# A change to a kernel

A Trainium2 kernel in Tile. Each change is traced through the code before it is run; then its result is given, and at the end why.

## The inputs

From the reference program:

~~~python
kernel_name = 'mk_hybrid_d4_jaxref_r8_e2a317'
~~~

The reference program's inputs, by name, type and shape:

~~~text
L0_attn_a_x: float32 [4, 512, 128]
L0_attn_a_rms1_w: float32 [128]
L0_attn_a_rms2_w: float32 [128]
L0_attn_a_in_proj_w: float32 [512, 128]
L0_attn_a_conv_w: float32 [256, 4]
L0_attn_a_conv_b: float32 [256]
L0_attn_a_x_proj_w: float32 [40, 256]
L0_attn_a_dt_proj_w: float32 [256, 8]
L0_attn_a_dt_proj_b: float32 [256]
L0_attn_a_A_log: float32 [256, 16]
L0_attn_a_D_skip: float32 [256]
L0_attn_a_out_proj_w: float32 [128, 256]
L0_attn_a_fc1_w: float32 [256, 128]
L0_attn_a_fc1_b: float32 [256]
L0_attn_a_fc2_w: float32 [256, 256]
L0_attn_a_fc2_b: float32 [256]
L0_attn_a_fc3_w: float32 [128, 256]
L0_attn_a_fc3_b: float32 [128]
L0_attn_b_Wq: float32 [128, 128]
L0_attn_b_bq: float32 [128]
L0_attn_b_Wk: float32 [128, 128]
L0_attn_b_bk: float32 [128]
L0_attn_b_Wv: float32 [128, 128]
L0_attn_b_bv: float32 [128]
L0_attn_b_Wo: float32 [128, 128]
L0_attn_b_bo: float32 [128]
L0_ffn_weight: float32 [128, 128]
L0_ffn_alpha: float32 [1]
L0_ffn_bias: float32 [128]
L1_attn_a_Wq: float32 [128, 128]
L1_attn_a_Wk: float32 [128, 128]
L1_attn_a_Wv: float32 [128, 128]
L1_attn_a_Wo: float32 [128, 128]
L1_attn_a_bo: float32 [128]
L1_attn_b_Wq: float32 [16, 128, 64]
L1_attn_b_Wk: float32 [16, 128, 64]
L1_attn_b_Wv: float32 [16, 128, 64]
L1_attn_b_Wp: float32 [1024, 128]
L1_attn_b_bp: float32 [128]
L1_ffn_k0: bool [256, 512]
L1_ffn_k1: bool [512, 512]
L1_ffn_k2: bool [512, 128]
L1_ffn_s0: float32 []
L1_ffn_s1: float32 []
L1_ffn_s2: float32 []
L2_attn_a_WQ: float32 [128, 128]
L2_attn_a_WK: float32 [128, 128]
L2_attn_a_WV: float32 [128, 128]
L2_attn_b_Wq: float32 [128, 128]
L2_attn_b_bq: float32 [128]
L2_attn_b_Wk: float32 [128, 128]
L2_attn_b_bk: float32 [128]
L2_attn_b_Wv: float32 [128, 128]
L2_attn_b_bv: float32 [128]
L2_attn_b_Wo: float32 [128, 128]
L2_attn_b_bo: float32 [128]
L2_ffn_gate_w: float32 [128, 8]
L2_ffn_gate_b: float32 [8]
L2_ffn_w1: float32 [8, 128, 512]
L2_ffn_b1: float32 [8, 512]
L2_ffn_w2: float32 [8, 512, 128]
L2_ffn_b2: float32 [8, 128]
L3_attn_a_norm_w: float32 [128]
L3_attn_a_norm_b: float32 [128]
L3_attn_a_W_in: float32 [128, 512]
L3_attn_a_conv_w: float32 [256, 4]
L3_attn_a_conv_b: float32 [256]
L3_attn_a_x_proj_w: float32 [256, 33]
L3_attn_a_dt_w: float32 [256]
L3_attn_a_dt_b: float32 [256]
L3_attn_a_A_log: float32 [256, 16]
L3_attn_a_D: float32 [256]
L3_attn_a_W_out: float32 [256, 128]
L3_attn_b_Wq: float32 [128, 128]
L3_attn_b_bq: float32 [128]
L3_attn_b_Wk: float32 [128, 128]
L3_attn_b_bk: float32 [128]
L3_attn_b_Wv: float32 [128, 128]
L3_attn_b_bv: float32 [128]
L3_attn_b_W1: float32 [128, 128]
L3_attn_b_b1: float32 [128]
L3_attn_b_W2: float32 [128, 16]
L3_attn_b_b2: float32 [16]
L3_ffn_w_gate: int32 [384, 128]
L3_ffn_w_up: int32 [384, 128]
L3_ffn_w_down: int32 [128, 384]
~~~

## The kernel

This version passes the check below. Parts that the changes do not touch are left out, as marked.

~~~python
from contextlib import ExitStack
import heapq
import numpy as np
import concourse.bass as bass
import concourse.tile as tile
from concourse import mybir
from concourse._compat import with_exitstack
F32 = mybir.dt.float32
F32R = mybir.dt.float32r
BF16 = mybir.dt.bfloat16
I32 = mybir.dt.int32
U8 = mybir.dt.uint8
AF = mybir.ActivationFunctionType
ALU = mybir.AluOpType
AX = mybir.AxisListType
P = 128
NB = 4
T = 512
NC = 4
BIG = 1.0e30
SLOT = T + 4
ORDER = (
# ... lines 23 to 35 stand in the diff
    "L0a_p": (
        ("xp", 512), ("u", 256), ("out", 256), ("fc2", 512), ("fc3", 256), ("fb3", 128), ("vec", 6), ("A", 32),
        ("rms", 2), ("fb", 4), ("xd", 16), ("dtw", 256), ("rsel", 128),
    ),
    "L0f": (("w", 128), ("bias", 128), ("alpha", 1)),
    "L0b_s": (("q", 512), ("k", 512), ("v", 128)),
    "L0b_p": (("qb", 4), ("kb", 4), ("vb", 128), ("o", 128), ("ob", 128), ("smask", 6)),
    "L1a_s": (("q", 128), ("k", 128), ("v", 128)),
    "L1a_p": (("o", 128), ("ob", 128), ("tri", 128), ("lower", 128), ("bmask", 512), ("hmask", 16)),
    "L1b_s": (("q", 1024), ("k", 1024), ("v", 1024)),
    "L1b_p": (("o", 1024), ("ob", 128), ("k2", 8), ("ones", 32)),
# ... lines 47 to 52 left out
    "L3a_p": (
        ("xp", 512), ("u", 256), ("out", 256), ("xd", 256), ("vec", 8), ("A", 32), ("nrm", 2), ("rsel", 128),
# ... lines 55 to 60 left out
    at, n = {}, 0
# ... lines 62 to 64 left out
        at[f] = n
        n += w
    return at, n
def cut(c):
    return slice(c * P, c * P + P)
class Wide:
    def __init__(self, tiles):
        self.tiles = tiles
# ... lines 73 to 77 left out
class Net:
    def __init__(self, ctx, tc, a):
        self.tc, self.nc, self.a = tc, tc.nc, a
        self.n, self.turn, self.layer = 0, {}, None
        def pool(name, bufs, **kw):
            return ctx.enter_context(tc.tile_pool(name=name, bufs=bufs, **kw))
        self.cp, self.sm = pool("cp", 1), pool("sm", 4)
        self.pp = pool("pp", 1, space=bass.MemoryType.PSUM)
# ... lines 86 to 103 left out
    def f(self, tag, bufs=2, dt=F32, cols=T):
        return self.wk.tile([P, cols], dt, tag=tag, name=self.nm(tag), bufs=bufs)[:]
    def fr(self, tag, bufs=2, cols=T):
        return self.f(tag, bufs, F32R, cols)
    def f4(self, tag, bufs=2):
        return self.f(tag, bufs).rearrange("p (c i) -> p c i", c=NC)
    def g(self, dt=F32, cols=T):
        n = self.nm("w")
        return self.wp.tile([P, cols], dt, tag=n, name=n, bufs=1)[:]
    def stage(self, dt=F32, cols=T):
        return self.cp.tile([P, T], dt, tag="stage", name=self.nm("stage"), bufs=3)[:, :cols]
    def small(self, shape, tag, dt=F32, bufs=3):
        return self.sm.tile(list(shape), dt, tag=tag, name=self.nm(tag), bufs=bufs)
    def psum(self, use="acc", shape=None):
        i = self.turn[self.layer, use] = self.turn.get((self.layer, use), -1) + 1
        turns = TURNS.get(self.layer, USES)[use]
        tag = turns[i % len(turns)]
        t = self.pp.tile([P, T], F32, tag=tag, name=self.nm(tag), bufs=BANKS[tag])
        if shape is None:
            return t[:]
        n = int(np.prod(shape))
        names = "abcd"[:len(shape)]
        return t[:, :n].rearrange(f"p ({' '.join(names)}) -> p {' '.join(names)}", **dict(zip(names, shape)))
# ... lines 127 to 148 left out
        at, _ = place(PACKS[name])
# ... lines 150 to 157 left out
        tiles = []
# ... lines 159 to 163 left out
    def wsplit(self, name, scale=None):
        hi, lo = [], []
        for s in self.blocks(name):
            if scale is not None:
                scale(s)
# ... lines 169 to 176 left out
    def acc(self, out, pairs):
# ... lines 178 to 194 left out
    def rsqrt(self, v, eps, n=NC):
# ... lines 196 to 199 left out
        t = self.small((P, n), f"rt{n}")
        nc.vector.tensor_scalar(y[:].bitcast(I32), ve[:].bitcast(I32), -0.5, float(0x5F3759DF), ALU.mult, ALU.add)
# ... lines 202 to 224 left out
    def to_fm(self, xt, use="acc"):
        tp = self.psum(use)
        for c in range(NC):
            self.nc.tensor.transpose(tp[:, cut(c)], xt[:, c, :], self.ident[:])
        return tp
    def split_fm(self, tp, pad=0, bufs=4):
        nc = self.nc
        hi, lo = (self.fr("xhl", bufs, pad + T) for _ in range(2))
# ... lines 233 to 235 left out
        nc.scalar.copy(hi[:, pad:], tp)
        nc.vector.tensor_tensor(lo[:, pad:], tp, hi[:, pad:].bitcast(F32), ALU.subtract)
# ... lines 238 to 245 left out
    def ln_fm(self, b, keep=0, bufs=4):
        xt, _, _ = self.ln(b, keep)
        return self.split_fm(self.to_fm(xt, "pre"), bufs=bufs)
# ... lines 249 to 254 left out
    def final(self, parts, use="acc"):
        po = self.psum(use, (NC, P))
        for c in range(NC):
            self.acc(po[:, c, :], [(lf(cut(c)), rhs) for lf, rhs in parts])
        return po
    def prep_L0f(self):
# ... lines 261 to 264 left out
        ab = self.small((P, 1), "l0f_abs", bufs=1)
        nc.vector.tensor_reduce(ab[:], wt, AX.X, ALU.add, apply_absolute_value=True)
        pd = self.psum()
        self.acc(pd[:, 0:1], [(self.ones[:], ab[:])])
        dl = self.small((P, 2), "l0f_d", bufs=1)
# ... lines 270 to 291 left out
    def prep_L1f(self):
# ... lines 293 to 314 left out
        s = self.small((P, 3), "l1f_s", bufs=1)
# ... lines 316 to 320 left out
    def L1f(self, b, w):
        return [(0, 1.5, self.L1f_(b, w))]
    def L1f_(self, b, w):
# ... lines 324 to 327 left out
        for m in range(4):
            ph = self.psum("mm")
            c = cut(m)
            self.acc(ph, [(w["w0"][:, c], hi), (w["w0"][:, c], lo)])
            t = self.f("t")
            nc.scalar.activation(t, ph, AF.Relu, scale=w["s"][:, 0:1])
# ... lines 334 to 338 left out
        for m in range(4):
            ph = self.psum("mm")
# ... lines 341 to 344 left out
            self.acc(ph, pairs)
            h1.append(self.f("h1", 4))
            nc.scalar.activation(h1[m], ph, AF.Relu, scale=w["s"][:, 1:2])
# ... lines 348 to 352 left out
    def prep_L3f(self):
        nc = self.nc
        w = {}
        s = float(np.float32(1.0 / 127.0))
# ... lines 357 to 376 left out
    def L3f(self, b, w):
        return [(0, 2.0, self.L3f_(b, w))]
    def L3f_(self, b, w):
# ... lines 380 to 383 left out
        for m in range(3):
            pg, pu = self.psum("mm"), self.psum("S")
            self.acc(pg, self.p3(w["gu"], cut(m), x))
            self.acc(pu, self.p3(w["gu"], cut(3 + m), x))
            t = self.f("h", 6)
            nc.scalar.activation(t, pg, AF.Tanh, scale=0.5)
# ... lines 390 to 395 left out
    def prep_mamba(self, pre, rms=None):
        nc = self.nc
        w = self.wplain(pre + "_p")
# ... lines 399 to 404 left out
        for t in self.blocks(pre + "_taps"):
# ... lines 406 to 412 left out
        cb = self.small((P, 2), pre + "cb", bufs=1)
        nc.vector.tensor_scalar(cb[:], w["vec"][:, 0:2], 0.5, None, ALU.mult)
        w["cb"] = cb
        def scale(s):
# ... lines 417 to 420 left out
        w.update(self.wsplit(pre + "_s", scale))
        yield
        an = w["A"]
# ... lines 424 to 426 left out
        tiles = []
# ... lines 428 to 433 left out
    def mamba_a(self, x, w, s):
        nc = self.nc
        n = s["bufs"]
        us, zs = s["us"], s["zs"] = [], []
        for h in range(2):
            pu = self.psum("mm")
# ... lines 440 to 443 left out
            cv, u = self.f("cv"), self.f("us", n["us"])
# ... lines 445 to 447 left out
            us.append(u)
            yield
        for h in range(2):
            pz = self.psum("mm")
            yield from self.slow(pz, self.p3(w["z"], cut(h), x, slice(3, 3 + T)))
            z = self.f("zs", n["us"])
            nc.scalar.activation(z, pz, AF.Tanh, scale=0.5)
# ... lines 455 to 462 left out
    def mamba_s(self, w, s):
        nc = self.nc
        us = s["us"]
        xp, xd, vec = w["xp"], w["xd"], w["vec"]
        a, m = [self.f("al") for _ in range(2)], [self.f("em") for _ in range(2)]
        if "dtw" in w:
            pr = self.psum("mm")
            self.acc(pr[:8], [(xd[:, 8 * kc:8 + 8 * kc], us[kc]) for kc in range(2)])
            dr = self.f("dr", 1)
            nc.scalar.copy(dr[:8], pr[:8])
            yield
            for h in range(2):
                pd = self.psum("mm")
                self.acc(pd, [(w["dtw"][:8, cut(h)], dr[:8])])
# ... lines 477 to 479 left out
        else:
            pd = self.psum("mm")
            yield from self.slow(pd, [(xd[:, cut(kc)], us[kc]) for kc in range(2)], 1)
            for h in range(2):
                for o, fn in ((a, AF.Identity), (m, AF.Abs)):
                    nc.scalar.activation(o[h], pd, fn, scale=vec[:, 6 + h:7 + h], bias=vec[:, 2 + h:3 + h])
                yield
        for k in range(2):
            pb = self.psum("mm")
            yield from self.slow(pb, [(xp[:, cut(2 * k + kc)], us[kc]) for kc in range(2)], 1)
            s[k] = self.f(f"bc{k}", s["bufs"]["bc"][k])
# ... lines 491 to 493 left out
        for h in range(2):
            nc.scalar.activation(m[h], m[h], AF.Exp, scale=-1.0)
# ... lines 496 to 500 left out
        for h in range(2):
# ... lines 502 to 505 left out
            nc.vector.tensor_tensor(a[h], dt[h], us[h], ALU.mult)
            yield
    def mamba_d(self, h, s):
        nc = self.nc
        for r in range(2):
            c, o = slice(64 * r, 64 * r + 64), slice(64 - 64 * r, 128 - 64 * r)
            for n in ("dt", "du"):
                v = s[n + "32"][h]
                d = self.fr(n + "s", s["bufs"]["dts"])
# ... lines 515 to 518 left out
    def mamba_b(self, half, w, s):
        nc = self.nc
        us, zs, Bb, Cb, n = s["us"], s["zs"], s[0], s[1], s["bufs"]
        for gg in range(4):
            mms = []
            for j in range(4):
# ... lines 525 to 527 left out
                pdt = self.psum("S")
                nc.tensor.matmul(pdt, sel, s["dt"][q], start=True, stop=True)
                dA = self.f("dA", n["dA"])
                nc.scalar.activation(dA, pdt, AF.Exp, scale=w["A"][:, g:g + 1])
                pdu = self.psum("S")
                nc.tensor.matmul(pdu, sel, s["du"][q], start=True, stop=True)
                nc.vector.tensor_tensor(pdu, pdu, Bb, ALU.mult)
                hs = self.f("hs", n["hs"])
                nc.vector.tensor_tensor_scan(hs, dA, pdu, 0.0, ALU.mult, ALU.add)
                hc = self.f("hc", n["hc"])
                nc.gpsimd.tensor_tensor(hc, hs, Cb, ALU.mult)
                mms.append(lambda j=j, hc=hc: nc.tensor.matmul(
                    py[32 * j:32 * j + 32, :], w["rsel"][:, 32 * gg:32 * gg + 32], hc,
# ... lines 541 to 544 left out
            if not gg:
                py = self.psum()
            self.together(mms)
            yield
        u = us[half]
        nc.vector.scalar_tensor_tensor(u, u, w["vec"][:, 4 + half:5 + half], py, ALU.mult, ALU.add)
        nc.vector.tensor_tensor(u, u, zs[half], ALU.mult)
        yield
# ... lines 553 to 559 stand in the diff
            (t[1] + 17 * n - 10, 2.0, self.mamba_d(1, s)), (t[1] + 17.5 * n, n, self.mamba_b(1, w, s)),
            (t[1] + 35 * n, 3.0, last),
        ]
    def prep_L0a(self):
        return self.prep_mamba("L0a", True)
    def L0a(self, b, w):
        s = {"bufs": MAMBA["L0a"]}
        return self.mamba(w, s, self.L0a_a(b, w, s), self.L0a_b(b, w, s))
    def L0a_a(self, b, w, s):
# ... lines 569 to 578 left out
        x = self.split_fm(self.to_fm(xs, "mm"), 3)
        yield
        yield from self.mamba_a(x, w, s)
    def L0a_b(self, b, w, s):
# ... lines 583 to 595 left out
        x2s = self.split_fm(self.to_fm(x2))
        yield
        h1 = []
        for m in range(2):
            ph = self.psum()
            self.acc(ph, self.p3(w["fc1"], cut(m), x2s))
# ... lines 602 to 605 left out
        for m in range(2):
            ph = self.psum()
            self.acc(ph, [(w["fc2"][:, cut(2 * kc + m)], h1[kc]) for kc in range(2)])
# ... lines 609 to 615 left out
    def prep_L3a(self):
        return self.prep_mamba("L3a")
    def L3a(self, b, w):
        s = {"bufs": MAMBA["L3a"]}
        return self.mamba(w, s, self.L3a_a(b, w, s), self.L3a_b(b, w, s))
    def L3a_a(self, b, w, s):
# ... lines 622 to 629 left out
        tp = self.to_fm(xs, "mm")
        t = self.f("cv")
        nc.scalar.activation(t, tp, AF.Identity, scale=w["nrm"][:, 0:1], bias=w["nrm"][:, 1:2])
# ... lines 633 to 638 left out
    def prep_att8(self, pre):
        w = self.wsplit(pre + "_s")
        yield
        w.update(self.wplain(pre + "_p"))
        yield
        return w
    def strips(self, w, n, hg, x):
        nc = self.nc
        pq = self.psum("pre")
        self.acc(pq, self.p3(w[n], cut(hg), x))
        t = self.f("t")
        nc.scalar.activation(t, pq, AF.Identity, bias=w[n + "b"][:, hg:hg + 1])
# ... lines 651 to 656 left out
    def values(self, w, x, bufs=8):
        nc = self.nc
        out = []
        for c in range(NC):
            v = self.f("vp", bufs).rearrange("p (h d) -> p h d", h=16)
            nc.gpsimd.memset(v, 0.0)
            nc.gpsimd.memset(v[:, :, 8:9], 1.0)
            pv = self.psum("pre")
            self.acc(pv[:, :P], self.p3t(w["v"], slice(0, P), x, cut(c)))
            i = pv[:, :P].rearrange("p (h d) -> p h d", h=16)
# ... lines 667 to 671 left out
        return out
    def heads_tm(self, o, v, r):
        self.nc.vector.tensor_tensor(
            o.rearrange("p c (h d) -> p c h d", d=8), v[:, :, :, 0:8],
            r.unsqueeze(3).broadcast_to(list(r.shape) + [8]), ALU.mult,
        )
    def project(self, at, wo):
# ... lines 679 to 692 stand in the diff
        s["x"] = self.ln_fm(b, 1)
        self.addb(b, w["ob"])
        yield
    def att8_v(self, w, s):
        s["vp"] = self.values(w, s["x"], 6)
        yield
    def att8_p(self, hg, w, s):
        nc = self.nc
        x = s["x"]
        k = self.strips(w, "k", hg, x)
        yield
        km = []
        for h in range(4):
            t = self.fr("km", 12)
            nc.gpsimd.tensor_scalar(t, k.bitcast(F32), w["smask"][:, 2 + h:3 + h], 1.0, ALU.mult, ALU.mult)
            km.append(t)
        yield
        s[hg] = km, self.strips(w, "q", hg, x)
        yield
    def att8_s(self, hg, w, s, causal):
        nc = self.nc
        km, q = s[hg]
        mt = self.mmt[hg % 2]
        for c in range(NC):
            n = P * (c + 1) if causal else T
            for h in range(4):
                o = self.psum("S")
                nc.tensor.matmul(o[:, :n], q[:, cut(c)], km[h][:, :n], start=True, stop=not causal)
                if causal:
                    nc.tensor.matmul(
                        o[:, n - P:n], self.mask["ident2"][:], self.mask["neg_ij"][:], start=False, stop=True
                    )
                nc.vector.tensor_reduce(mt[:, c, 32 * h + 24:32 * h + 25], o[:, :n], AX.X, ALU.max, negate=True)
            yield
        q2 = self.fr("q2")
        nc.vector.tensor_tensor(q2, q.bitcast(F32), self.to_fm(mt, "mx"), ALU.add)
        s[hg] = km, q2
        yield
    def att8_t(self, b, hg, w, s, scale, causal):
        nc = self.nc
        km, q2 = s.pop(hg)
        vp = s["vp"]
        for c in range(NC):
            i0 = c * P if causal else 0
            mms = []
            for h in range(4):
                o = self.psum("mm")
                nc.tensor.matmul(o[:, i0:], km[h][:, cut(c)], q2[:, i0:], start=True, stop=not causal)
                if causal:
                    nc.tensor.matmul(
                        o[:, i0:i0 + P], self.mask["ident2"][:], self.mask["neg_ji"][:], start=False, stop=True
                    )
                p = self.f("p", 8)
                nc.scalar.activation(p[:, i0:], o[:, i0:], AF.Exp, scale=scale)
                mms.append(lambda h=h, p=p: nc.tensor.matmul(
                    po[32 * h:32 * h + 32, i0:], vp[c][:, 4 * hg + h, :], p[:, i0:],
                    start=(c == 0), stop=(c == NC - 1),
                ))
            if not c:
                po = self.psum()
            self.together(mms)
            yield
        os = self.f4("os")
        nc.scalar.copy(os, po.rearrange("p (c i) -> p c i", c=NC))
        if hg == 0:
            s["at"] = self.f4("at", 1)
        v = self.to_fm(os, "tr").rearrange("p (c h d) -> p c h d", c=NC, h=4)
        r = self.small((P, NC, 4), "a8_r")
        nc.vector.reciprocal(r[:], v[:, :, :, 8])
        self.heads_tm(s["at"][:, :, 32 * hg:32 * hg + 32], v, r[:])
        yield
        if hg == 3:
            self.addp(b, self.project(s["at"], w["o"]))
            yield
# ... lines 767 to 777 stand in the diff
        w.update(self.wplain("L1a_p"))
        yield
        return w
    def feature(self, w, x, tag):
        nc = self.nc
        pq = self.psum("mm")
        self.acc(pq, self.p3(w, slice(0, P), x))
        e = self.f("e")
        nc.vector.tensor_scalar(e, pq, 0.0, None, ALU.min)
        nc.scalar.activation(e, e, AF.Exp)
        q = self.f(tag)
        nc.vector.scalar_tensor_tensor(q, pq, 0.0, e, ALU.max, ALU.add)
# ... lines 790 to 796 stand in the diff
        self.addb(b, w["ob"])
        yield
        q = self.feature(w["q"], x, "q")
        k = self.feature(w["k"], x, "k")
        yield
        vp = self.values(w, x)
        yield
        kt = self.f4("kt")
        nc.scalar.copy(kt.rearrange("p c i -> p (c i)"), self.to_fm(k.rearrange("p (c i) -> p c i", c=NC)))
        pk = self.psum()
        self.acc(pk, [(w["lower"], k)])
        qk = self.f("qk", 1)
        nc.vector.tensor_tensor(qk, q, pk, ALU.mult)
        yield
        pz = self.psum("acc", (NC, 16))
        for c in range(NC):
            self.acc(pz[:, c, :], [(qk[:, cut(c)], w["hmask"])])
        z = self.small((P, NC, 16), "la_z")
        nc.vector.tensor_scalar(z[:], pz, 1e-6, None, ALU.add)
        nc.vector.reciprocal(z[:], z[:])
        s.update(q=q, k=k, vp=vp, kt=kt, z=z)
        yield
    def L1a_b(self, b, w, s):
# ... lines 820 to 826 stand in the diff
            if c:
                sb = self.f("sb")
                nc.vector.tensor_tensor(sb, sacc, w["bmask"], ALU.mult)
            if c < NC - 1:
                nc.tensor.matmul(
                    sacc, kt[:, c, :], vp[c].rearrange("p h d -> p (h d)"),
                    start=(c == 0), stop=(c == NC - 2), skip_group_check=True,
                )
            for hg in range(4):
                qz = self.f4("qz")
                nc.gpsimd.tensor_tensor(
                    qz, q[:, cs].unsqueeze(1).broadcast_to([P, 4, P]),
                    w["hmask"][:, 4 * hg:4 * hg + 4].unsqueeze(2).broadcast_to([P, 4, P]), ALU.mult,
                )
                pS = self.psum("mm")
                self.acc(pS, [(k[:, cs], qz.rearrange("p h i -> p (h i)"))])
# ... lines 843 to 847 left out
                o = po[:, cut(hg)]
                if c:
                    nc.tensor.matmul(o, sb[:, cut(hg)], q[:, cs], start=True, stop=False)
                for h in range(4):
                    nc.tensor.matmul(
                        po[32 * h:32 * h + 32, cut(hg)], vp[c][:, 4 * hg + h, :], p[:, h, :],
# ... lines 854 to 856 left out
            os = self.f4("os")
            nc.scalar.copy(os.rearrange("p g i -> p (g i)"), po)
            v = self.to_fm(os, "S").rearrange("p (c h d) -> p c h d", c=1, h=16)
# ... lines 860 to 863 left out
    def prep_L1b(self):
        nc = self.nc
        w = self.wsplit("L1b_s")
        yield
        w.update(self.wplain("L1b_p"))
        w["K2"] = []
        for h in range(8):
            t = self.g(F32R)
            r = slice(64, 128)
            nc.vector.tensor_copy(t[r, :], w["k2"][r, h:h + 1].broadcast_to([64, T]))
            w["K2"].append(t)
        yield
# ... lines 876 to 888 stand in the diff
        s["x"] = self.ln_fm(b, 1)
        self.addb(b, w["ob"])
        yield
    def L1b_p(self, pr, w, s):
        nc = self.nc
        lo, hi = slice(0, 64), slice(64, 128)
        x = s["x"]
# ... lines 896 to 908 stand in the diff
            r = slice(64 * i, 64 * i + 64)
            q1, k1, q2 = (self.fr(n, 6) for n in ("q1", "k1", "q2"))
            k2 = w["K2"][(2 * pr + i) % 8]
            nc.scalar.copy(q1[lo, :], pq[r, :])
            nc.gpsimd.tensor_scalar(q1[hi, :], q1[lo, :].bitcast(F32), 1.0, 1.0, ALU.mult, ALU.mult)
            nc.vector.tensor_tensor(q2[lo, :], pq[r, :], q1[lo, :].bitcast(F32), ALU.subtract)
            nc.scalar.copy(k1[lo, :], pk[r, :])
            nc.vector.tensor_tensor(k1[hi, :], pk[r, :], k1[lo, :].bitcast(F32), ALU.subtract)
            nc.gpsimd.tensor_scalar(k2[lo, :], k1[lo, :].bitcast(F32), 1.0, 1.0, ALU.mult, ALU.mult)
            out.append((q1, k1, q2, k2))
            yield
        s[pr] = out
    def L1b_s(self, pr, w, s):
        nc = self.nc
        hi = slice(64, 128)
        mt = self.mmt[pr % 2]
        for i, (q1, k1, q2, k2) in enumerate(s[pr]):
            o = K2ROWS[(2 * pr + i) % 8]
            for c in range(NC):
                pS = self.psum("S")
# ... lines 929 to 935 stand in the diff
    def L1b_t(self, b, pr, w, s):
        nc = self.nc
        V = s.pop(("V", pr))
        heads = s.pop(pr)
        sums = s["sum", pr] = [self.f("sum", 6) for _ in range(2)]
        for c in range(NC):
            mms = []
            for i, (q1, k1, q2, k2) in enumerate(heads):
                o = self.psum("mm")
                self.acc(o, [(k1[:, cut(c)], q1), (k2[:, cut(c)], q2)])
                p = self.f("p", 4) if c else sums[i]
                nc.scalar.activation(p, o, AF.Exp, scale=0.125)
                h = 64 * (2 * (pr % 2) + i)
# ... lines 949 to 953 left out
            if not c:
                po = self.psum()
            self.together(mms)
            yield
        os = self.f("os", 3)
        nc.scalar.copy(os, po)
        yield
# ... lines 961 to 967 stand in the diff
        ])
        rt = self.f4("rt", 1)
# ... lines 970 to 976 stand in the diff
            rb = self.f4("rb", 1)
            nc.scalar.copy(
                rb.rearrange("p c (h e) -> p c h e", h=2),
# ... lines 980 to 990 stand in the diff
        w = self.wsplit("L2a_s")
        yield
        return w
    def L2a(self, b, w):
        return [(0, 2.0, self.L2a_(b, w))]
    def L2a_(self, b, w):
        nc = self.nc
# ... lines 998 to 1001 left out
        for n in "qk":
            pq = self.psum()
            self.acc(pq, self.p3(w[n], slice(0, P), x))
            t = self.f(n)
            nc.scalar.copy(t, pq)
# ... lines 1007 to 1009 left out
        pv = self.psum("acc", (NC, P))
        for c in range(NC):
            self.acc(pv[:, c, :], self.p3t(w["v"], slice(0, P), x, cut(c)))
        V = self.f4("V")
        nc.scalar.copy(V, pv)
        yield
        scale = float(128.0 ** -0.5)
        for c in range(NC):
            n = P * (c + 1)
            pS = self.psum("mm")
# ... lines 1020 to 1026 left out
            nc.vector.tensor_scalar(m[:, 0:1], m[:, 0:1], -scale, None, ALU.mult)
            p = self.f("p")
            nc.scalar.activation(p[:, :n], t[:, :n], AF.Exp, scale=scale, bias=m[:, 0:1], accum_out=m[:, 1:2])
            nc.vector.reciprocal(m[:, 1:2], m[:, 1:2])
            tp = self.psum("S")
            for j in range(c + 1):
                nc.tensor.transpose(tp[:, cut(j)], p[:, cut(j)], self.ident[:])
            pt = self.f("pt")
            nc.scalar.copy(pt[:, :n], tp[:, :n])
            po = self.psum()
            self.acc(po[:, :P], [(pt[:, cut(j)], V[:, j, :]) for j in range(c + 1)])
            nc.vector.scalar_tensor_tensor(X[:, c, :], po[:, :P], m[:, 1:2], X[:, c, :], ALU.mult, ALU.add)
            yield
    def prep_L2f(self):
        w = self.wplain("L2f_p")
        yield
        w.update(self.wsplit("L2f_s"))
        yield
# ... lines 1045 to 1051 stand in the diff
        yield
        pg = self.psum("S", (NC, 8))
        for c in range(NC):
            self.acc(pg[:, c, :], self.p3t(w["g"], slice(0, 8), x, cut(c)))
        l = self.small((P, NC, 8), "g_l")
        nc.vector.tensor_tensor(l[:], pg, w["gb"].unsqueeze(1).broadcast_to([P, NC, 8]), ALU.add)
        m = self.small((P, NC), "g_m")
        nc.vector.tensor_reduce(m[:], l[:], AX.X, ALU.max)
        nc.vector.tensor_tensor(l[:], l[:], m[:].unsqueeze(2).broadcast_to([P, NC, 8]), ALU.subtract)
        nc.scalar.activation(l[:], l[:], AF.Exp)
        nc.vector.tensor_reduce(m[:], l[:], AX.X, ALU.add)
        nc.vector.reciprocal(m[:], m[:])
        nc.vector.tensor_tensor(l[:], l[:], m[:].unsqueeze(2).broadcast_to([P, NC, 8]), ALU.mult)
        yield
        gt, ge = (self.f("rank", cols=256).rearrange("p (c a e) -> p c a e", c=NC, a=8) for _ in range(2))
        tl = w["tril8"].rearrange("p (a e) -> p a e", a=8)
        for c in range(NC):
            o = l[:, c, :].unsqueeze(1).broadcast_to([P, 8, 8])
            t = l[:, c, :].unsqueeze(2).broadcast_to([P, 8, 8])
            nc.vector.tensor_tensor(gt[:, c], o, t, ALU.is_gt)
            nc.vector.tensor_tensor(ge[:, c], o, t, ALU.is_ge)
            nc.vector.tensor_tensor(ge[:, c], ge[:, c], tl, ALU.mult)
        nc.vector.tensor_tensor(gt, gt, ge, ALU.max)
        mk = s["mk"] = self.small((P, NC, 8), "g_mk")
        nc.vector.tensor_reduce(mk[:], gt, AX.X, ALU.add)
        nc.vector.tensor_scalar(mk[:], mk[:], 1.5, None, ALU.is_lt)
        yield
        tp = self.psum()
        for c in range(NC):
            nc.tensor.transpose(tp[:8, cut(c)], mk[:, c, :], self.ident[:])
        mf = self.f("t")
        nc.scalar.copy(mf[:8], tp[:8])
        self.addp(b, self.final([(lambda c: mf[:8, c], w["b2"][:8])]))
        yield
    def L2f_b(self, b, w, s):
        nc = self.nc
        X = self.X[b]
        x, mk = s["x"], s["mk"]
        for e in range(8):
            h = []
            for fc in range(4):
                ph = self.psum("mm")
                self.acc(ph, self.p3(w["w1"], cut(4 * e + fc), x))
                h.append(self.f("h", 5))
                nc.scalar.activation(h[fc], ph, AF.Relu, bias=w["b1"][:, 4 * e + fc:4 * e + fc + 1])
                if fc % 2:
                    yield
            po = self.final([(lambda c, fc=fc: h[fc][:, c], w["w2"][:, cut(4 * e + fc)]) for fc in range(4)])
            t = self.f4("t")
            nc.vector.tensor_tensor(t, po, mk[:, :, e:e + 1].broadcast_to([P, NC, P]), ALU.mult)
            nc.gpsimd.tensor_tensor(X, X, t, ALU.add)
            yield
    def prep_L3b(self):
        w = self.wsplit("L3b_s")
        yield
        w.update(self.wplain("L3b_p"))
        w.update(self.wround("L3b_r"))
        w["qn"] = []
        for k in range(2):
            t = self.g(F32R)
            self.nc.gpsimd.memset(t.bitcast(F32), 0.0)
            w["qn"].append(t)
        yield
# ... lines 1115 to 1121 stand in the diff
        yield
        pj = []
        st = self.small((16, 2, 6), "d_st")
        mv = self.small((16, 2, 2), "d_mv")
        ts = []
        for i, n in enumerate("qk"):
            pq = self.psum()
            self.acc(pq, self.p3(w[n], slice(0, P), x))
            ts.append(self.f("t"))
            nc.scalar.activation(ts[i], pq, AF.Identity, bias=w["vec"][:, i:i + 1])
        yield
        t1 = []
        for i in range(2):
            tv = ts[i].rearrange("p (b l) -> p l b", l=16)
            p1 = self.psum("acc", (4, 16, 8))
            for hq in range(4):
                r = slice(32 * hq, 32 * hq + 32)
                for l in range(16):
                    nc.tensor.matmul(p1[r, :, l, :], tv[r, l, :], self.ident[r, r], start=True, stop=True)
# ... lines 1141 to 1143 left out
        vp = s["vp"] = self.values(w, x, 8)
# ... lines 1145 to 1150 left out
        for i in range(2):
            p2 = self.psum("acc", (4, 4, 32))
# ... lines 1153 to 1157 left out
        for i, n in enumerate("qk"):
            ph = self.psum()
            self.acc(ph, [(w["w1"], x2[i])])
# ... lines 1161 to 1163 left out
            self.acc(pp[:16], [(w["w2"], g)])
# ... lines 1165 to 1170 left out
        self.acc(pm[:, :P], [(self.ones[:], vc[:, c, :]) for c in range(NC)])
# ... lines 1172 to 1191 left out
        tq = self.psum("acc", (2, NC, 16))
# ... lines 1193 to 1195 left out
        qk = s["qk"] = self.small((P, 2, NC, 16), "d_qk", bufs=3)
        nc.scalar.copy(qk[:], tq)
        pks = self.psum()
        self.acc(pks[:, :16], [(self.ones[:], qk[:, 1, c, :]) for c in range(NC)])
# ... lines 1200 to 1204 left out
    def L3b_b(self, b, w, s):
        nc = self.nc
        X = self.X[b]
        vp, qs, qk, ks, nk = (s[n] for n in ("vp", "qs", "qk", "ks", "nk"))
        at = self.f4("t")
        for hg in range(4):
            rr = [[None] * 4 for _ in range(NC)]
            for h in range(4):
                hd = 4 * hg + h
                pb = self.psum("mm" if h % 2 else "S")
                nc.tensor.matmul(pb, w["sel3"][:, cut(hd)], qs, start=True, stop=True)
                qb = self.f("qb", 3)
                nc.scalar.copy(qb, pb)
                for c in range(NC):
                    r = rr[c][h] = self.f("r", 20)
                    if c == 3:
                        nc.scalar.activation(r, pb, AF.Relu, bias=nk[:, c, hd:hd + 1])
                    else:
                        nc.vector.tensor_scalar(r, qb, qk[:, 1, c, hd:hd + 1], 0.0, ALU.subtract, ALU.max)
                yield
            po = self.psum()
            for c in range(NC):
                self.together([
                    lambda h=h: nc.tensor.matmul(
                        po[32 * h:32 * h + 32, :], vp[c][:, 4 * hg + h, :], rr[c][h],
                        start=(c == 0), stop=(c == NC - 1),
                    )
                    for h in range(4)
                ])
            os = self.f4("os")
            nc.scalar.copy(os, po.rearrange("p (c i) -> p c i", c=NC))
            v = self.to_fm(os).rearrange("p (c h d) -> p c h d", c=NC, h=4)
            r, t = self.small((P, NC, 4), "a8_r"), self.small((P, NC, 4), "d_t")
            hs = slice(4 * hg, 4 * hg + 4)
            nc.vector.tensor_scalar(t[:], qk[:, 0, :, hs], -float(T), None, ALU.mult)
            nc.vector.tensor_tensor(t[:], t[:], ks[:, hs].unsqueeze(1).broadcast_to([P, NC, 4]), ALU.add)
            nc.vector.scalar_tensor_tensor(r[:], v[:, :, :, 8], 2.0, t[:], ALU.mult, ALU.add)
            nc.vector.tensor_scalar(r[:], r[:], 1e-4, 0.5, ALU.max, ALU.mult)
            nc.vector.reciprocal(r[:], r[:])
            self.heads_tm(at[:, :, 32 * hg:32 * hg + 32], v, r[:])
            yield
        nc.gpsimd.tensor_tensor(X, X, at, ALU.add)
        yield
SPANS = {
    "L0a": (60, 165), "L0f": (7, 6), "L0b": (60, 100), "L1a": (33, 65), "L1f": (16, 16), "L1b": (105, 145),
# ... lines 1250 to 1256 stand in the diff
        row = []
        per, span = SPANS[n]
        if i:
            per0, span0 = SPANS[order[i - 1]]
            if n in EARLY:
                per0, span0 = EARLY[n]
        if order[i + 1:] and order[i + 1] in EARLY:
            per, span = EARLY[order[i + 1]]
        for b in range(nb):
            t = 0
            if b:
                t = row[-1] + per
            elif i and n not in EARLY:
                t = S[-1][-1] + per0
            if i:
                t = max(t, S[-1][b] + span0)
            row.append(t)
        S.append(row)
    return S
@with_exitstack
def tile_net(ctx: ExitStack, tc: tile.TileContext, a, out, order=ORDER, nb=NB):
# ... lines 1278 to 1286 left out
    S = starts(order, nb)
# ... lines 1288 to 1293 left out
    def pool(n, i):
        st = ExitStack()
        side = "right" if ORDER.index(order[i]) % 2 else "left"
        return st, st.enter_context(tc.tile_pool(name=f"{n}{i}", bufs=1, reuse_waits="tile", side=side))
# ... lines 1298 to 1303 left out
    def layer(i, b):
# ... lines 1305 to 1314 left out
        for t, dt, g in items:
            add(S[i][b] + t, dt, i, counted(g, (i, b)))
# ... lines 1317 to 1322 left out
    def run(i, gen):
        net.layer = order[i]
# ... lines 1325 to 1331 left out
    for i, n in enumerate(order):
        for b in range(nb):
            add(S[i][b], 1.0, i, layer(i, b))
    for b in range(nb):
        add(S[-1][b] + SPANS[order[-1]][1] + 20, 1.0, len(order) - 1, store(b))
# ... lines 1337 to 1347 left out
def layout(i):
    f4 = np.float32
# ... lines 1350 to 1383 left out
    d["L0a_s"] = dict(z=win[:, 256:], fc1=np.asarray(i[p + "fc1_w"]).T)
    d["L0a_p"] = dict(
# ... lines 1386 to 1388 left out
        vec=col(i[p + "conv_b"], i[p + "dt_proj_b"], i[p + "D_skip"]), A=al(i[p + "A_log"]),
# ... lines 1390 to 1393 left out
    d["L0f"] = dict(w=np.asarray(i[p + "weight"]).T, bias=rows(i[p + "bias"], P), alpha=rows(i[p + "alpha"], 1))
# ... lines 1395 to 1403 left out
    for n, p in (("L0b", "L0_attn_b_"), ("L2b", "L2_attn_b_")):
        d[n + "_s"] = dict(
            q=strips(np.asarray(i[p + "Wq"]).T), k=strips(np.asarray(i[p + "Wk"]).T), v=np.asarray(i[p + "Wv"]).T
        )
        d[n + "_p"] = dict(
# ... lines 1409 to 1414 left out
    d["L1a_p"] = dict(
# ... lines 1416 to 1420 left out
    d["L1b_s"] = {n: np.asarray(i[p + "W" + n]).transpose(1, 0, 2).reshape(P, 1024) for n in "qkv"}
    k2 = np.zeros((P, 8))
    k2[K2ROWS, range(8)] = 1
    d["L1b_p"] = dict(
# ... lines 1425 to 1436 left out
    d["L2f_s"] = dict(w1=np.asarray(i[p + "w1"]).transpose(1, 0, 2).reshape(P, 4096), g=i[p + "gate_w"])
    d["L2f_p"] = dict(
# ... lines 1439 to 1446 left out
    d["L3a_s"] = dict(z=win[:, 256:])
    d["L3a_p"] = dict(
        xp=np.concatenate([kc(rep(xp[:, 1:17]), 2), kc(rep(xp[:, 17:33]), 2)], 1),
        xd=kc(np.concatenate([xp[:, 0:1]] * P, 1), 2), u=win[:, :256], out=kc(i[p + "W_out"], 2),
        vec=col(i[p + "conv_b"], i[p + "dt_b"], i[p + "D"], i[p + "dt_w"]), A=al(i[p + "A_log"]),
# ... lines 1452 to 1455 left out
    d["L3b_p"] = dict(
# ... lines 1457 to 1462 left out
    d["L3b_r"] = dict(sel3=s3.reshape(P, 2048))
# ... lines 1464 to 1467 left out
        at, n = place(fields)
# ... lines 1469 to 1476 left out
_OUTS = [((4, 512, 128), "float32")]
# ... lines 1478 to 1491 left out
~~~

## The check

Each version is built for the chip and then run in the instruction-level simulator with its race detector on. The run must end, and the outputs must be finite and agree with the reference within bounds. A version can fail by a data race, a semaphore race, a deadlock, NaN or inf, wrong values, a read of memory that it has not written, or a refusal by the build. The simulator fills memory that was never written with NaN and refuses most reads of bytes that still belong to an earlier tile. Tile gives a tile its slot at its first write; tiles of one tag take their slots in the order in which the code first writes them, while other ready work may be reordered; a deadlock over slots is found when the kernel is built.

## Change 1, to the kernel above

~~~diff
--- before.py
+++ after.py
@@ -23,13 +23,23 @@
     "L0a", "L0f", "L0b", "L0f", "L1a", "L1f", "L1b", "L1f",
     "L2a", "L2f", "L2b", "L2f", "L3a", "L3f", "L3b", "L3f",
 )
-BANKS = {"A":3,"B":3,"E":2}
-USES = {"S":"A","mm":"B","acc":"E","pre":"E","mx":"E","tr":"E"}
-TURNS = {}
+BANKS = {"A": 2, "C": 1, "B": 2, "D": 1, "E": 1, "G": 1}
+USES = {"S": "AAC", "mm": "BBD", "acc": "E", "pre": "G", "mx": "A", "tr": "A"}
+MAMBA_TURNS = {"S": "AACBD", "mm": "E", "acc": "EG", "pre": "E", "mx": "A", "tr": "A"}
+FFN_TURNS = {"S": "A", "mm": "BBD", "acc": "EGC", "pre": "EGC", "mx": "EGC", "tr": "EGC"}
+TURNS = {
+    "L0a": MAMBA_TURNS, "L3a": MAMBA_TURNS, "L1f": FFN_TURNS, "L2a": FFN_TURNS, "L2f": FFN_TURNS, "L3f": FFN_TURNS, "L3b": FFN_TURNS,
+    "L1b": {"S": "A", "mm": "BBD", "acc": "E", "pre": "GC", "mx": "A", "tr": "GC"},
+    "L1a": {"S": "A", "mm": "B", "acc": "DEG", "pre": "DEG", "mx": "C", "tr": "DEG"},
+}
+TIMES = {
+    "L0a": (35, 75, 58), "L3a": (35, 75, 58), "L0b": (14, 1.05, 2.3, 2.4), "L2b": (12, 1.05, 2.3, 2.5),
+    "L1b": (12.5, 1.05, 2.3), "L1a": (30, 1.5), "L2f": (25, 2.1), "L3b": (45, 2.0),
+}
 K2ROWS = (89, 90, 91, 92, 121, 122, 123, 124)
 MAMBA = {
-    "L0a": dict(us=6, bc=(2, 2), dts=6, dA=4, hs=4, hc=8, t=(35, 75), per=58),
-    "L3a": dict(us=4, bc=(2, 1), dts=4, dA=3, hs=3, hc=4, t=(35, 75), per=58),
+    "L0a": dict(us=6, bc=(2, 2), dts=6, dA=4, hs=4, hc=8),
+    "L3a": dict(us=4, bc=(2, 1), dts=4, dA=3, hs=3, hc=4),
 }
 PACKS = {
     "L0a_s": (("z", 256), ("fc1", 256)),
@@ -553,7 +563,8 @@
     def mamba_o(self, w, s):
         return self.final([(lambda c, kc=kc: s["us"][kc][:, c], w["out"][:, cut(kc)]) for kc in range(2)])
     def mamba(self, w, s, first, last):
-        t, n = s["bufs"]["t"], s["bufs"]["per"] / 35
+        *t, n = TIMES[self.layer]
+        n /= 35
         return [
             (0, 1.1, first), (t[0], 2.0, self.mamba_s(w, s)),
             (t[1] - 10, 2.0, self.mamba_d(0, s)), (t[1], n, self.mamba_b(0, w, s)),
@@ -679,14 +690,15 @@
         af = self.f("af", 1)
         self.nc.scalar.copy(af, self.to_fm(at))
         return self.final([(lambda c: af[:, c], wo)])
-    def att8(self, b, w, per, scale, causal):
+    def att8(self, b, w, scale, causal):
         s = {}
-        out = [(0, 4.0, self.att8_i(b, w, s)), (10 + 1.7 * per, per / 6, self.att8_v(w, s))]
+        per, ts, tt, tv = TIMES[self.layer]
+        out = [(0, 4.0, self.att8_i(b, w, s)), (tv * per, per / 6, self.att8_v(w, s))]
         for hg in range(4):
             t = 10 + hg * per
             out += [
-                (t, per / 3, self.att8_p(hg, w, s)), (t + 1.05 * per, per / 5, self.att8_s(hg, w, s, causal)),
-                (t + 2.3 * per, per / 5, self.att8_t(b, hg, w, s, scale, causal)),
+                (t, per / 3, self.att8_p(hg, w, s)), (t + ts * per, per / 5, self.att8_s(hg, w, s, causal)),
+                (t + tt * per, per / 5, self.att8_t(b, hg, w, s, scale, causal)),
             ]
         return out
     def att8_i(self, b, w, s):
@@ -767,11 +779,11 @@
     def prep_L0b(self):
         return self.prep_att8("L0b")
     def L0b(self, b, w):
-        return self.att8(b, w, 14, 19.5 / 128.0, False)
+        return self.att8(b, w, 19.5 / 128.0, False)
     def prep_L2b(self):
         return self.prep_att8("L2b")
     def L2b(self, b, w):
-        return self.att8(b, w, 12, float(1.0 / np.sqrt(np.float32(8.0))), True)
+        return self.att8(b, w, float(1.0 / np.sqrt(np.float32(8.0))), True)
     def prep_L1a(self):
         w = self.wsplit("L1a_s")
         yield
@@ -790,7 +802,7 @@
         return q
     def L1a(self, b, w):
         s = {}
-        return [(0, 4.0, self.L1a_a(b, w, s)), (30, 1.5, self.L1a_b(b, w, s))]
+        return [(0, 4.0, self.L1a_a(b, w, s)), (TIMES["L1a"][0], TIMES["L1a"][1], self.L1a_b(b, w, s))]
     def L1a_a(self, b, w, s):
         nc = self.nc
         x = self.ln_fm(b)
@@ -820,7 +832,7 @@
         nc = self.nc
         q, k, vp, kt, z = (s[n] for n in ("q", "k", "vp", "kt", "z"))
         at = self.f4("at")
-        sacc = self.psum()
+        sacc = self.psum("mx")
         for c in range(NC):
             cs = cut(c)
             po = self.psum()
@@ -876,13 +888,13 @@
         return w
     def L1b(self, b, w):
         s = {}
-        per = 12.5
+        per, ts, tt = TIMES["L1b"]
         out = [(0, 4.0, self.L1b_i(b, w, s))]
         for pr in range(8):
             t = 10 + pr * per
             out += [
-                (t, per / 3, self.L1b_p(pr, w, s)), (t + 1.05 * per, per / 3, self.L1b_s(pr, w, s)),
-                (t + 2.3 * per, per / 5, self.L1b_t(b, pr, w, s)),
+                (t, per / 3, self.L1b_p(pr, w, s)), (t + ts * per, per / 3, self.L1b_s(pr, w, s)),
+                (t + tt * per, per / 5, self.L1b_t(b, pr, w, s)),
             ]
         return out
     def L1b_i(self, b, w, s):
@@ -896,13 +908,13 @@
         if pr % 2 == 0:
             V = s["V", pr] = s["V", pr + 1] = [self.f("V", 8, cols=256) for _ in range(NC)]
             for c in range(NC):
-                pv = self.psum("S")
+                pv = self.psum("pre")
                 self.acc(pv[:, :256], self.p3t(w["v"], slice(128 * pr, 128 * pr + 256), x, cut(c)))
                 nc.scalar.copy(V[c], pv[:, :256])
         yield
-        pq = self.psum("S")
+        pq = self.psum("pre")
         self.acc(pq, self.p3(w["q"], cut(pr), x))
-        pk = self.psum("S")
+        pk = self.psum("pre")
         self.acc(pk, self.p3(w["k"], cut(pr), x))
         out = []
         for i in range(2):
@@ -929,7 +941,7 @@
                 nc.tensor.matmul(pS, q1[:, cut(c)], k1, start=True, stop=True)
                 nc.vector.tensor_reduce(mt[:, c, o:o + 1], pS, AX.X, ALU.max, negate=True)
             yield
-        tp = self.to_fm(mt, "S")
+        tp = self.to_fm(mt, "mx")
         for q1, k1, q2, k2 in s[pr]:
             nc.scalar.copy(q2[hi, :], tp[hi, :])
         yield
@@ -961,7 +973,7 @@
         s["os", pr] = os
         if pr % 2 == 0:
             return
-        rs = self.psum()
+        rs = self.psum("tr")
         self.together([
             lambda h=h, p=p: nc.tensor.matmul(rs[32 * h:32 * h + 32, :], w["ones"], p, start=True, stop=True)
             for h, p in enumerate(s.pop(("sum", pr - 1)) + s.pop(("sum", pr)))
@@ -970,7 +982,7 @@
         nc.scalar.copy(rt.rearrange("p c i -> p (c i)"), rs)
         yield
         rc = self.small((P, NC, 4), "b_rc")
-        nc.vector.reciprocal(rc[:], self.to_fm(rt).rearrange("p (c h d) -> p c h d", c=NC, h=4)[:, :, :, 0])
+        nc.vector.reciprocal(rc[:], self.to_fm(rt, "tr").rearrange("p (c h d) -> p c h d", c=NC, h=4)[:, :, :, 0])
         yield
         ons = []
         for k in range(2):
@@ -980,11 +992,11 @@
                 rc[:, :, 2 * k:2 * k + 2].unsqueeze(3).broadcast_to([P, NC, 2, 64]),
             )
             on = self.f("on")
-            nc.vector.tensor_tensor(on, s.pop(("os", pr - 1 + k)), self.to_fm(rb), ALU.mult)
+            nc.vector.tensor_tensor(on, s.pop(("os", pr - 1 + k)), self.to_fm(rb, "tr"), ALU.mult)
             ons.append(on)
             yield
         self.addp(b, self.final(
-            [(lambda c, k=k: ons[k][:, c], w["o"][:, cut(pr - 1 + k)]) for k in range(2)]
+            [(lambda c, k=k: ons[k][:, c], w["o"][:, cut(pr - 1 + k)]) for k in range(2)], "tr"
         ))
         yield
     def prep_L2a(self):
@@ -1045,7 +1057,7 @@
         return w
     def L2f(self, b, w):
         s = {}
-        return [(0, 5.0, self.L2f_a(b, w, s)), (25, 2.1, self.L2f_b(b, w, s))]
+        return [(0, 5.0, self.L2f_a(b, w, s)), (TIMES["L2f"][0], TIMES["L2f"][1], self.L2f_b(b, w, s))]
     def L2f_a(self, b, w, s):
         nc = self.nc
         x = s["x"] = self.ln_fm(b, 1)
@@ -1115,7 +1127,7 @@
         return w
     def L3b(self, b, w):
         s = {}
-        return [(0, 5.0, self.L3b_a(b, w, s)), (45, 2.0, self.L3b_b(b, w, s))]
+        return [(0, 5.0, self.L3b_a(b, w, s)), (TIMES["L3b"][0], TIMES["L3b"][1], self.L3b_b(b, w, s))]
     def L3b_a(self, b, w, s):
         nc = self.nc
         x = self.ln_fm(b)
@@ -1250,7 +1262,7 @@
     "L2a": (13, 16), "L2f": (52, 78), "L2b": (52, 90), "L3a": (70, 140), "L3f": (9, 10), "L3b": (42, 90),
 }
 ALONE = ()
-EARLY = {"L3a": (70, 60)}
+EARLY = {"L3a": (52, 230)}
 def starts(order, nb):
     S = []
     for i, n in enumerate(order):
~~~

### Trace

1. The diff in order.
   - `BANKS`, `USES` and `TURNS`: PSUM tags become A2 C1 B2 D1 E1 G1, with per-layer turn strings.
   - `TIMES` takes over the emission times, and `MAMBA` loses `t` and `per`.
   - `mamba`, `att8`, `L0b`, `L2b`, `L1a`, `L1b`, `L2f` and `L3b` read `TIMES`.
   - `sacc` moves from `acc` to `mx`.
   - `L1b_p` moves pv, pq and pk from S to `pre`; the transpose of `mt` goes to `mx`.
   - `L1b_t` moves rs, the two `to_fm` calls and `final` to `tr`.
   - `EARLY["L3a"]` goes from (70, 60) to (52, 230).

2. Space. Each PSUM tile is `[P, T]` F32, which is 2 KiB, one bank. The sum is 2+1+2+1+1+1 = 8, and before it was 3+3+2 = 8. The Trainium skill's PSUM page gives 8 banks per partition, so it fits exactly. SBUF shapes do not change.

3. Names. `turns = TURNS.get(self.layer, USES)[use]` indexes a string, and every letter used (A, B, C, D, E, G) is a key of `BANKS`. Each dictionary has all six uses, L1b and L1a included. L0f, L0b and L2b fall to `USES`. `*t, n = TIMES[self.layer]` on (35, 75, 58) gives t=[35, 75] and n=58, as before. `per, ts, tt, tv` matches the 4-tuples of L0b and L2b, and L1b has three values. `net.layer = order[i]` in `run` sets the key. How `layer` itself is driven is partly left out, but it is queued with the same index i.

4. `att8_v` times. L0b: 2.4*14 = 33.6 against 10+23.8 = 33.8. L2b: 2.5*12 = 30 against 30.4. The first `att8_t` is at 42.2 and 37.6, so `s["vp"]` exists before it is read. With 6 `vp` slots and 4 tiles a batch, batch b+1 reuses vp[0] and vp[1] at 93.6, after hg=3 read them at 84.2 and 87.0.

5. Does `po` on single bank E lock `att8`? `po` is taken at step 0 and copied out at step 4, 11.2 later, while the next hg starts 14 later. `project` uses `to_fm` on E, copies to `af`, then uses `final` on E, so these are sequential. The strips and values are on G, the scores on A and C, the maxima and `tr` on A. The `mx` tile depends only on S tiles emitted earlier. No held tile asks for its own tag.

6. L1b: pq and pk are alive together. The `pre` turn is "GC", and the two calls stand next to each other with no yield between, so one is G and the other C whatever the parity left by pv and `ln_fm`. Both stay held across the yield of the i loop. `tr` also uses G and C: does a tr tile lock with them? Releasing pq and pk needs slots of q1, k1 and q2 (6 each, three pairs). Pair pr+3 issues at about 41.7, while `L1b_t(pr)` last reads at 36.25, already emitted. V has 8 slots: V for pr=4 at 50 follows `L1b_t(1)`, which ends at 48.75. So pq, pk and pv never need a later tr tile; tr merely waits. rs, rt and rb take one bank at a time.

7. L1b's `acc` is now only `po` on E: taken at 28.75, copied at 38.75, next taken at 41.25. S and `mx` share A with two slots; each pS is reduced at once, and `to_fm(mt, "mx")` follows all of them.

8. L1a: `sacc` on C is held over the c loop. Inside L1a the letters are A, B and D/E/G, so nothing of the layer asks for C. Batch b+1 takes it 33 later, after the c=3 read of sb.

9. Next, L1f against L1a. L1f's `pre` cycles E, G, C, and its mm uses B and D. The suspicion: a `pre` tile waits for C held by `sacc`, L1f's ph on B waits for that, and L1a's later pS on B queues behind ph. By `starts`, L1a stands at 0, 33, 66, 99 and L1f at 99+33 = 132, then 148, 164, 180, relative. If `pre` is called once per L1f batch, C comes first at 164; `sacc` of b=3 starts at 129 and finishes before about 164. So that ring does not form.

10. The same question for `po`. L1a makes nine `acc` calls a batch, so b=3's four po tiles are about D, E, G, D. The E `pre` at 132 meets po on D. The G `pre` at 148 comes after the c=2 po if each c takes four 1.5 steps (129, 135, 141, 147). The yields of that loop are left out, so this margin is not proved; the printed lines show no closed ring.

11. Mamba: `py` is on E or G, held over four steps, while mm, pre and half of acc use E. S uses A, C, B and D, and the rest of `mamba_b` needs only S tiles. In L0a, `mamba_s(b+1)` starts at 95, before py(b,1) at 104. Its E tiles need `us` of b+1, the `dr` slot and `em` slots freed in `mamba_s` of b, `al` slots, the last freed by `mamba_d` from 93.2, and bc slots (two each). None needs py(b,1).

12. L3a has one slot for `bc1`, so pb for b+1 on E waits until `mamba_b(b,1)` is done. A ring needs py(b,1) to queue on E behind that pb. py(b,1) is emitted in the first step at 75+29 = 104; `mamba_s(b+1)` starts at 70+35 = 105 and reaches `bc1` several steps later. py comes first, so no ring.

13. `EARLY`: L2f gets period 52 and L3a starts 230 after L2f. L2f's batches stand at 0, 52, 104, 156, and its b part runs 25 to about 75, so the fourth ends near 231. L3a then stands at 230, 300, 370, 440, with far less overlap than 60 gave. The x of batch b, with four `xhl` slots, is free before batch b+2 at 104.

14. L2f, L3f and L3b. In L3f, pg is on B or D and pu on A. L3b's pb is on A or B/D; `final` and `to_fm` rotate over E, G and C, so consecutive acc tiles differ. L3b_a's left-out lines may hold an acc tile longer, but no printed line does.

15. Operands: every moved tile is still written by TensorE and read by ScalarE or VectorE. The skill's rule that GpSimd cannot access PSUM is not touched. Bank conflicts between engines are ordered by tile dependencies, and two live tiles never share a bank.

16. Weighing. No race, bad read or value change appears. The riskiest new access is `py` on E beside mm on E in L3a, closed by py being emitted at 104 before 105. A slot deadlock around L1a and L1f remains the only real rival. The forecast is a pass.

Verdict before the run: it passes the check (chance of passing: 69 in 100).

### Result

The version passed the check.

## Why change 1 passed

A near version deadlocked:

~~~text
DeadlockException: Deadlock detected!
Tile d_var_7989_26596 (needed by I-26597, InstMemset from kernel.py::1181) is waiting for a slot of tag 'd_var' of pool 'sm' (bufs=3); all of that tag's slots are held by d_var_7534_24843, d_var_7651_25328, d_var_7820_25962.
Tile vp_2376_6986 (needed by I-6987, InstMemset from kernel.py::662) is waiting for a slot of tag 'vp' of pool 'k4' (bufs=8); all of that tag's slots are held by vp_2219_6442, vp_2221_6450, vp_2223_6458, vp_2225_6466, vp_2278_6644, vp_2280_6652, vp_2282_6660, vp_2284_6668.
[cut]
~~~

From that version to this one (the hunks that bear on the fault; 8 others are left out):

~~~diff
--- before.py
+++ after.py
@@ -24,11 +24,21 @@
     "L2a", "L2f", "L2b", "L2f", "L3a", "L3f", "L3b", "L3f",
 )
-BANKS = {"A":2,"C":1,"B":2,"D":1,"E":1,"G":1}
-USES = {"S":"AAC","mm":"BBD","acc":"E","pre":"G","mx":"A","tr":"A"}
-TURNS = {}
+BANKS = {"A": 2, "C": 1, "B": 2, "D": 1, "E": 1, "G": 1}
+USES = {"S": "AAC", "mm": "BBD", "acc": "E", "pre": "G", "mx": "A", "tr": "A"}
+MAMBA_TURNS = {"S": "AACBD", "mm": "E", "acc": "EG", "pre": "E", "mx": "A", "tr": "A"}
+FFN_TURNS = {"S": "A", "mm": "BBD", "acc": "EGC", "pre": "EGC", "mx": "EGC", "tr": "EGC"}
+TURNS = {
+    "L0a": MAMBA_TURNS, "L3a": MAMBA_TURNS, "L1f": FFN_TURNS, "L2a": FFN_TURNS, "L2f": FFN_TURNS, "L3f": FFN_TURNS, "L3b": FFN_TURNS,
+    "L1b": {"S": "A", "mm": "BBD", "acc": "E", "pre": "GC", "mx": "A", "tr": "GC"},
+    "L1a": {"S": "A", "mm": "B", "acc": "DEG", "pre": "DEG", "mx": "C", "tr": "DEG"},
+}
+TIMES = {
+    "L0a": (35, 75, 58), "L3a": (35, 75, 58), "L0b": (14, 1.05, 2.3, 2.4), "L2b": (12, 1.05, 2.3, 2.5),
+    "L1b": (12.5, 1.05, 2.3), "L1a": (30, 1.5), "L2f": (25, 2.1), "L3b": (45, 2.0),
+}
 K2ROWS = (89, 90, 91, 92, 121, 122, 123, 124)
 MAMBA = {
-    "L0a": dict(us=6, bc=(2, 2), dts=6, dA=4, hs=4, hc=8, t=(35, 75), per=58),
-    "L3a": dict(us=4, bc=(2, 1), dts=4, dA=3, hs=3, hc=4, t=(35, 75), per=58),
+    "L0a": dict(us=6, bc=(2, 2), dts=6, dA=4, hs=4, hc=8),
+    "L3a": dict(us=4, bc=(2, 1), dts=4, dA=3, hs=3, hc=4),
 }
 PACKS = {
@@ -821,5 +833,5 @@
         q, k, vp, kt, z = (s[n] for n in ("q", "k", "vp", "kt", "z"))
         at = self.f4("at")
-        sacc = self.psum()
+        sacc = self.psum("mx")
         for c in range(NC):
             cs = cut(c)
~~~

The place most likely to break is `L1a_b`, where `sacc` accumulates over the c loop while each trip also needs a `po`. Now `sacc = self.psum("mx")` takes C, which nothing else printed in L1a uses. `po` turns through "DEG".

In the near version `sacc = self.psum()` and `po = self.psum()` both took `acc`, with `TURNS = {}` "E", and E had one bank. At c=0 `sacc` is written first and takes E, so `po` waits. `sacc` is released only after the `sb` read at c=3. That `sb` has two slots, so it needs the c=1 slot back, which the c=1 `po` matmuls must first read. They need E. The ring closes.

The printed part of the message does not name tag E, which `sacc` and `po` shared. It fits: L1a is index 4, the stuck `vp` is in pool `k4`, and eight held `vp` are two batches of `values(w, x)`, so the third waits. The `d_var` wait in `sm` is likely downstream. The kernel before the change held `sacc` and `po` together under "E":2. The deciding rule, that a slot is taken at first write and held until all accessors finish, is Tile's; the message shows only that slots ran out.

On a chip. No chip run of this version is shown, and a pass in the simulator leaves that open.

The trace in hindsight. Step 8 decided it: `sacc` alone on C. It did not set this beside the single E bank, and step 16 ranked L3a's `py` above it.

Step 6 is false: "rs, rt and rb take one bank at a time". `rt` and `rb` come from `self.f4`, which is SBUF; only `rs`, their transposes and the `final` output take banks. Step 6 also says that `L1b_t(1)` ends at 48.75. That is only its last c step: the code then copies `os`, and an odd pair goes on to `rs` and `final`. The claim about V needs only the c loop. Step 1 is loose too: `L0b` and `L2b` only drop an argument, and `att8` reads `TIMES`.

The other numbers recount: 93.6 in step 4, 41.7 and 36.25 in step 6, 105 in step 12, 231 in step 13. The 104 of steps 11 and 12 is the start of `mamba_b(b,1)`. That `py` is emitted in its first step, and is held over four, holds only if the left-out lines of the j loop have no yield, and the 17.5 steps that `mamba` allots to each half suggest that they have some.

Step 10 rested on left-out lines for nine `acc` calls and for the yields of the c loop; steps 11, 12 and 14 also leaned on unprinted lines. The pass settles the L1a and L1f doubt of steps 9 and 10 as to build deadlock.

To carry over. When PSUM tags are split into single banks, find each accumulator held across a loop and check that no tile taken inside that loop turns onto the same single-slot tag.
